# A change to a kernel

A Trainium2 kernel in Tile for eight cores. Each change is traced through the code before it is run; then its result is given, and at the end why.

## The inputs

From the reference program:

~~~python
kernel_name = 'mk_macaron_d1_jaxref_r4_9d2037'
~~~

The reference program's inputs, by name, type and shape, before any split over the cores:

~~~text
L0_attn_resid: bfloat16 [4, 1024, 256]
L0_attn_norm_w: bfloat16 [256]
L0_attn_skip_w: bfloat16 [512, 256]
L0_attn_in_w: bfloat16 [512, 256]
L0_attn_conv_w: bfloat16 [512, 4]
L0_attn_conv_b: bfloat16 [512]
L0_attn_wd1: bfloat16 [64, 512]
L0_attn_wd2: bfloat16 [512, 64]
L0_attn_wd2_b: bfloat16 [512]
L0_attn_wB: bfloat16 [16, 512]
L0_attn_wC: bfloat16 [16, 512]
L0_attn_A_log: bfloat16 [512, 16]
L0_attn_W_D: bfloat16 [512]
L0_attn_out_w: bfloat16 [256, 512]
L0_ffn_cn_w1: bfloat16 [256, 256]
L0_ffn_cn_b1: bfloat16 [256]
L0_ffn_cn_w2: bfloat16 [256, 128]
L0_ffn_cn_b2: bfloat16 [128]
L0_ffn_cn_w3: bfloat16 [128, 64]
L0_ffn_cn_b3: bfloat16 [64]
L0_ffn_cn_w4: bfloat16 [64, 1]
L0_ffn_cn_b4: bfloat16 [1]
L0_ffn_gc_w1: bfloat16 [256, 128]
L0_ffn_gc_b1: bfloat16 [128]
L0_ffn_gc_w2: bfloat16 [128, 64]
L0_ffn_gc_b2: bfloat16 [64]
L0_ffn_gc_w3: bfloat16 [64, 1]
L0_ffn_gc_b3: bfloat16 [1]
L0_ffn_adaptive_range: bfloat16 [1]
~~~

## The kernel

This version passes the check below. Lines that stand in the diff are not repeated here, as marked.

~~~python
import concourse.tile as tile
from concourse import bass, mybir
from concourse.libnrt import ArmIdentity, get_dma_mask_from_physical
from concourse.masks import make_identity
BF = mybir.dt.bfloat16
F32 = mybir.dt.float32
OP = mybir.AluOpType
AF = mybir.ActivationFunctionType
E = mybir.EngineType
GROUP = [list(range(8))]
# ... lines 11 to 18 stand in the diff
    nc = tc.nc
    V, S, G, T, Q = nc.vector, nc.scalar, nc.gpsimd, nc.tensor, nc.sync
    I = lambda k: ins["L0_" + k]
    with (
        tc.sbuf_pool(name="const", bufs=1) as cp,
        tc.sbuf_pool(name="work", bufs=2) as wp,
        tc.psum_pool(name="psum", bufs=1) as pp,
        tc.manual_schedule(engines={E.PE, E.Activation, E.DVE, E.Pool}),
    ):
        def C(shape, dtype, name):
            return cp.tile(shape, dtype, name=name)
        def PS(name, dtype=F32, shape=(128, 512)):
            return pp.tile(list(shape), dtype, name=name, tag="ps", bufs=4)
# ... lines 32 to 53 stand in the diff
        Q.dma_start(out=colb[:, 2:3], in_=I("ffn_gc_b1")[:].unsqueeze(1))
        Q.dma_start(out=colb[0:64, 3:4], in_=I("ffn_gc_b2")[:].unsqueeze(1))
        Q.dma_start(out=colb[:, 4:5], in_=I("ffn_adaptive_range")[:].unsqueeze(0).to_broadcast([128, 1]))
        w3 = load("w3", [128, 64], I("ffn_cn_w3")[:, :])
        w4c = C([65, 2], BF, "w4c")
        Q.dma_start(out=w4c[0:64, 0:1], in_=I("ffn_cn_w4")[:, :])
        Q.dma_start(out=w4c[64:65, 0:1], in_=I("ffn_cn_b4")[:].unsqueeze(0))
        Q.dma_start(out=w4c[0:64, 1:2], in_=I("ffn_gc_w3")[:, :])
        Q.dma_start(out=w4c[64:65, 1:2], in_=I("ffn_gc_b3")[:].unsqueeze(0))
# ... lines 63 to 71 stand in the diff
        Q.dma_start(out=cola[:, 26:30], in_=I("attn_W_D")[:].rearrange("(k p) -> p k", p=128))
        wdc = C([80, 512], BF, "wdc")
        Q.dma_start(out=wdc[0:64, :], in_=I("attn_wd1")[:, :])
        Q.dma_start(out=wdc[64:80, :], in_=I("attn_wC")[:, :])
# ... lines 76 to 82 stand in the diff
        sgn = C([128, 1], F32, "sgn")
        V.memset(sgn[0:64, :], 1.0)
        V.memset(sgn[64:128, :], -1.0)
        epst = C([128, 3], F32, "epst")
        V.memset(epst[:, 0:1], EPS)
        V.memset(epst[:, 1:2], EPS * EPS / (1 + EPS))
# ... lines 89 to 96 stand in the diff
        cmh = C([128, 2, 256], BF, "cmh")
        cmn = C([128, 2, 256], BF, "cmn")
        h3 = [C([65, 256], BF, f"h3{f}") for f in range(2)]
        g2 = C([65, 1], BF, "g2")
        for z in (*h3, g2):
            G.memset(z[64:65, :], 1.0)
# ... lines 103 to 108 stand in the diff
        pz = PS("pz")
        for _ in range(WARM):
            T.matmul(pz[:], zt[:, 0:128], zt[:], start=True, stop=True)
        st = C([128, 4, 6], F32, "st")
        mv = C([128, 4, 2], F32, "mv")
        rs1 = C([128, 4], F32, "rs1")
        xh = C([128, 4, 256], BF, "xh")
        t1 = C([128, 2, 512], BF, "t1")
        xT2 = C([128, 2, 512], BF, "xT2")
        msum1 = C([128, 2], F32, "msum1")
        pm = PS("pm", shape=(128, 2))
        def transp(src, hf):
            tp = PS("tp", BF, (128, 2, 256))
            for k in range(2):
                for q in range(2):
# ... lines 124 to 138 stand in the diff
            for tt in range(4):
                T.matmul(pm[:, k : k + 1], xh[:, tt, k * 128 : (k + 1) * 128], colm[:], start=tt == 0, stop=tt == 3)
        V.tensor_copy(msum1[:], pm[:])
# ... lines 142 to 149 stand in the diff
        gw3r = C([65, 128], BF, "gw3r")
        V.tensor_copy(gw3r[:], w4c[:, 1:2].to_broadcast([65, 128]))
        arf = C([128, 4], F32, "arf")
        V.tensor_scalar(arf[:, 0:1], colf[:, 4:5], sgn[:], None, OP.mult)
# ... lines 154 to 161 stand in the diff
            V.tensor_tensor(cmh[:, j, j * 128 : (j + 1) * 128], cmh[:, j, j * 128 : (j + 1) * 128], idp[:, 0, :], OP.add)
        V.tensor_scalar(cmn[:], cmh[:], -1.0, None, OP.mult)
        def gate(msum, i):
            gm = C([128, 2], BF, f"gm{i}")
            g1 = C([128, 1], BF, f"g1{i}")
            thg = C([128, 1], F32, f"thg{i}")
            off = C([128, 1], F32, f"off{i}")
            def s0():
                mg = C([128, 8, 2], F32, f"mg{i}")
                with tc.collective(replica_groups=GROUP, shared_outs=[mg[:]], sems=1) as cc:
                    inc = cc.remote_dma_broadcast_einops(mg[:], msum[:], remote_sem=cc.sems[0], repeat="R p f -> S p R f")
                    cc.wait_inc(cc.sems[0], inc, acquire=[mg[:]])
                mv4 = mg[:].rearrange("p (a b) f -> p a b f", b=2)
                V.tensor_tensor(gm[:].unsqueeze(1), mv4[:, bass.ds(pair, 1), 0, :], mv4[:, bass.ds(pair, 1), 1, :], OP.add)
            def s1():
                q1 = PS("q1", shape=(128, 1))
                for k in range(2):
                    T.matmul(q1[:], gw1[:, k, :], gm[:, k : k + 1], start=k == 0, stop=k == 1)
                S.activation(g1[:], q1[:], AF.Gelu, bias=gb1c)
            def s2():
                q2 = PS("q2", shape=(64, 1))
                T.matmul(q2[:], gw2[:], g1[:], start=True, stop=True)
                S.activation(g2[0:64, :], q2[:], AF.Gelu, bias=gb2c)
            def s3():
                q3 = PS("q3", shape=(128, 1))
                T.matmul(q3[:], gw3r[:], g2[:], start=True, stop=True)
                S.activation(thg[:], q3[:], AF.Tanh, scale=0.5)
                V.tensor_scalar(off[:], thg[:], arf[:, 2:3], arf[:, 3:4], OP.mult, OP.add)
# ... lines 190 to 216 stand in the diff
                for f in range(2):
                    p2 = PS("p2", shape=(128, 256))
                    for k in range(2):
                        T.matmul(p2[:], w2[:, k, :], h1[f][:, k, :], start=k == 0, stop=k == 1)
                    h2[f] = wp.tile([128, 256], BF, name="h2")
                    S.activation(h2[f][:], p2[:], AF.Gelu, bias=b2c)
                fill(c, 1)
                if c == 0:
                    steps[1]()
                for f in range(2):
                    p3 = PS("p3", shape=(64, 256))
                    T.matmul(p3[:], w3[:], h2[f][:], start=True, stop=True)
                    S.activation(h3[f][0:64, :], p3[:], AF.Gelu, bias=b3c)
                fill(c, 2)
                if c == 0:
                    steps[2]()
                for f in range(2):
                    p4 = PS("p4", shape=(128, 256))
                    T.matmul(p4[:], w4r[:], h3[f][:], start=True, stop=True)
                    th[f] = wp.tile([128, 256], BF, name="th")
# ... lines 237 to 257 stand in the diff
            sq = wp.tile([128, 2, 256], BF, name="sq")
            S.activation(sq[:], d, AF.Square)
            pv = PS("pv", shape=(128, 256))
            for k in range(2):
                T.matmul(pv[:], onesk[:], sq[:, k, :], start=k == 0, stop=k == 1)
            return pv
        def rpow(pv, e, scale=1.0):
            r = wp.tile([128, 256], F32, name="rst", bufs=4)
            S.activation(r[:], pv[:], AF.Abs_reciprocal_sqrt, bias=epst[:, e : e + 1], scale=scale)
            return r
        def bc(ap):
            return ap.unsqueeze(1).to_broadcast([128, 2, 256])
# ... lines 270 to 276 stand in the diff
        wbcT = C([128, 4, 32], BF, "wbcT")
        wdcT = C([128, 4, 80], BF, "wdcT")
# ... lines 279 to 297 stand in the diff
                cola[:, 26:30].unsqueeze(2).to_broadcast([128, 4, 128]),
                OP.mult,
            )
        def prep_wk(i):
            et, kd = i // 2, i % 2
            p = PS("pwk", shape=(128, 4, 128))
            T.matmul(p[:], inw[:, et, kd * 128 : (kd + 1) * 128], cdiag[:, et, :, :], start=True, stop=True)
            V.tensor_scalar(wk[:, kd, :, et * 128 : (et + 1) * 128], p[:], nw[:, kd : kd + 1], None, OP.mult)
        def prep_small():
            p = PS("pwdc", BF, (128, 4, 96))
            for et in range(4):
                T.transpose(p[:, et, 0:80], wdc[:, et * 128 : (et + 1) * 128], ident[0:80, 0:80])
                T.transpose(p[:, et, 80:96], wbr[:, et * 128 : (et + 1) * 128], ident[0:16, 0:16])
            V.tensor_copy(wdcT[:], p[:, :, 0:80])
            V.tensor_copy(wbcT[:, :, 0:16], p[:, :, 80:96])
            V.tensor_copy(wbcT[:, :, 16:32], p[:, :, 64:80])
            p = PS("pwd2", BF, (64, 512))
            for et in range(4):
                T.transpose(p[:, et * 128 : (et + 1) * 128], wd2[:, et, :], ident[:])
            V.tensor_copy(wd2T[:], p[:])
        def prep_skip():
            for kd in range(2):
                p = PS("psk", BF, (128, 4, 128))
                for et in range(4):
                    T.transpose(p[:, et, :], skw[:, et, kd * 128 : (kd + 1) * 128], ident[:])
                V.tensor_scalar(skT[:, kd, :], p[:].rearrange("p a b -> p (a b)"), nw[:, kd : kd + 1], None, OP.mult)
        def prep_out(part):
            if part < 2:
                p = PS("powc", shape=(128, 2, 256))
                for q in range(2):
                    et = part * 2 + q
                    for k in range(2):
                        T.matmul(p[:, q, :], ow[:, k, et * 128 : (et + 1) * 128], cmh[:, k, :], start=k == 0, stop=k == 1)
                S.mul(owc[:, part * 2 : part * 2 + 2, :], p[:], 2.0)
            else:
                k = part - 2
                p = PS("pow", BF, (128, 4, 128))
                for et in range(4):
                    T.transpose(p[:, et, :], ow[:, k, et * 128 : (et + 1) * 128], ident[:])
                S.copy(owT[:, :, k * 128 : (k + 1) * 128], p[:])
        base = C([128, 2, 512], F32, "base")
        pre = C([128, 2, 512], BF, "pre")
        xn = C([128, 2, 516], BF, "xn")
        xa = C([128, 2, 512], BF, "xa")
        halo = C([128, 2, 3], BF, "halo")
# ... lines 343 to 384 stand in the diff
        V.tensor_copy(halo[:], xn[:, :, 513:516])
        with tc.collective(replica_groups=GROUP, shared_outs=[hg[:, 1:9, :]], sems=1) as cc:
            inc = cc.remote_dma_broadcast_einops(hg[:, 1:9, :], halo[:].rearrange("p a b -> p (a b)"), remote_sem=cc.sems[0], repeat="R p f -> S p R f")
# ... lines 388 to 417 stand in the diff
            x_ = C([128, 512], BF, f"xs{et}")
            S.activation(x_[:], pcs[et][:], AF.Silu, bias=cbc[:, et : et + 1])
            xs.append(x_)
        def skip(et):
            pk = PS("pk")
            for kd in range(2):
                T.matmul(pk[:], skT[:, kd, et * 128 : (et + 1) * 128], xn[:, kd, 4:516], start=kd == 0, stop=kd == 1)
            z_ = C([128, 512], BF, f"zs{et}")
            S.activation(z_[:], pk[:], AF.Silu)
            zs.append(z_)
        skip(0)
        prc = PS("prc", shape=(80, 512))
        for et in range(4):
            T.matmul(prc[:], wdcT[:, et, :], xs[et][:], start=et == 0, stop=et == 3)
        rC = C([80, 512], BF, "rC")
        V.tensor_copy(rC[:], prc[:])
        pbt = PS("pbt", shape=(128, 4, 32))
        for tt in range(4):
            for et in range(4):
                T.matmul(pbt[:, tt, :], xs[et][:, tt * 128 : (tt + 1) * 128], wbcT[:, et, :], start=et == 0, stop=et == 3)
        bt2 = C([128, 4, 32, 2], BF, "bt2")
        V.tensor_copy(bt2[:], pbt[:].unsqueeze(3).to_broadcast([128, 4, 32, 2]))
        for et in range(1, 4):
            skip(et)
        delta, uT = [], []
        S.preload_act_table_set("softplus")
        for et in range(4):
            es = slice(et * 128, (et + 1) * 128)
            pd = PS("pd") if et % 2 else PY("pd")
            T.matmul(pd[:], wd2T[:, es], rC[0:64, :], start=True, stop=True)
            dl = C([128, 512], F32, f"delta{et}")
# ... lines 449 to 456 stand in the diff
            G.memset(t_[:], 0.0)
            rcg.append(t_)
        def mkdiag(i, name):
            b_ = C([128, 4, 128], BF, name)
            V.tensor_tensor(
                b_[:].rearrange("p a (b c) -> p a b c", c=2),
                ident[:].rearrange("p (b c) -> p b c", c=2).unsqueeze(1).to_broadcast([128, 4, 64, 2]),
                bt2[:, :, i, :].unsqueeze(2).to_broadcast([128, 4, 64, 2]),
                OP.mult,
            )
            return b_
        bd, cd = {}, {}
        def diags(lo, hi):
            for n in range(lo, hi):
# ... lines 471 to 477 stand in the diff
            pu = PS("pu", BF, (128, 4, 128))
            for tt in range(4):
                T.transpose(pu[:, tt, :], u[:, tt * 128 : (tt + 1) * 128], ident[:])
            ut = C([128, 4, 128], BF, f"uT{et}")
# ... lines 482 to 490 stand in the diff
        with tc.collective(replica_groups=GROUP, shared_outs=[r[:] for r in rcg], sems=len(rcg), stream="carry") as cc:
            def wait_group(g):
                cc.wait_inc(cc.sems[g], MASK_BITS, acquire=[rcg[g][:]])
            for arm in tc.SwitchCoreId([E.Pool], n=128):
                if arm.logical % 2 == 1:
                    cc.wait_entry_barrier(synchronizes=[])
                    wait_group(0)
            def expo(i):
                et, n = divmod(i, 16)
                aa[i] = wp.tile([128, 512], F32, name="a", bufs=5)
                S.activation(aa[i][:], delta[et][:], AF.Exp, scale=nA[:, et, n : n + 1])
            def outer(i):
                et, n = divmod(i, 16)
                pbs[i] = PS("pb")
                for tt in range(4):
                    T.matmul(pbs[i][:, tt * 128 : (tt + 1) * 128], uT[et][:, tt, :], bd[n][:, tt, :], start=True, stop=True)
            def mkcrep(n):
                if n not in ACTN:
                    pcr = PS("pcr")
                    T.matmul(pcr[:], sel[64:80, n, :], rC[64:80, :], start=True, stop=True)
                    S.copy(crep[:, n, :], pcr[:])
            def send(g):
                ck = wp.tile([128, NG], F32, name="ck", bufs=4)
                S.copy(ck[:], hh[g][:, :, 511])
                for arm in tc.SwitchCoreId([E.Pool], n=128):
                    if arm.logical % 2 == 0:
                        peer = ArmIdentity(int(arm) ^ 1, n=128)
                        m = get_dma_mask_from_physical(int(arm), int(peer))
                        cc.remote_dma(
# ... lines 520 to 527 stand in the diff
                if n in ACTN:
                    pht = PS("pht", BF, (128, 4, 128))
                    for tt in range(4):
                        T.transpose(pht[:, tt, :], h[:, tt * 128 : (tt + 1) * 128], ident[:])
                    hts[i] = wp.tile([128, 4, 128], BF, name="ht", bufs=3)
                    S.copy(hts[i][:], pht[:])
                else:
                    gqs[i] = wp.tile([128, 512], BF, name="gq", bufs=4)
                    G.tensor_tensor(gqs[i][:], h, crep[:, n, :], OP.mult)
            def cmul2(i):
                et, n = divmod(i, 16)
                if n in ACTN:
                    for tt in range(4):
                        T.matmul(py[et][:, tt * 128 : (tt + 1) * 128], hts[i][:, tt, :], cd[n][:, tt, :], start=False, stop=n == 15 and tt == 3)
                else:
                    T.matmul(py[et][:], ident[:], gqs[i][:], start=False, stop=n == 15)
            def close(et):
# ... lines 545 to 552 stand in the diff
                outer(i)
                mkcrep(i)
            for i in range(67):
                et, n = divmod(i, 16)
                if i < 64:
                    if n == 0:
                        py[et] = PY("py")
                        T.matmul(py[et][:], wDdiag[:, et, :], xs[et][:], start=True, stop=False)
                    if i % NG == 0:
                        hh[i // NG] = wp.tile([128, NG, 512], BF, name="hq", bufs=5)
                    if i + LA < 64:
                        expo(i + LA)
                    if i + LB < 64:
                        outer(i + LB)
                        if i + LB < 16:
                            mkcrep(i + LB)
# ... lines 569 to 576 stand in the diff
                    if n in ACTN:
# ... lines 578 to 600 stand in the diff
        msum3 = C([128, 2], F32, "msum3")
        V.tensor_tensor(msum3[:], ms4[:, 0, :], ms4[:, 1, :], OP.add)
        V.tensor_scalar(msum3[:], msum3[:], 1.0 / 1024, None, OP.mult)
        out = outs[0][:, :, :].flatten_outer_dims().rearrange("(r h p t) d -> h p r (t d)", h=2, t=2, p=128)
        px = {}
        def toks(ap, q):
# ... lines 607 to 632 stand in the diff
                cc.wait_inc(cc.sems[0], inc, acquire=[ev[:]])
            for h2 in range(2):
                Q.dma_start(out=out[f, :, h2 * 4 : (h2 + 1) * 4], in_=ev[:, h2 * 4 : (h2 + 1) * 4, :])
        steps, off = gate(msum3, 1)
        ffn(t3, steps, off, last2, post2, fill2)
~~~

## The check

Each version is built for the chip and then run in the instruction-level simulator with its race detector on. The run must end, and the outputs must be finite and agree with the reference within bounds. A version can fail by a data race, a semaphore race, a deadlock, NaN or inf, wrong values, a read of memory that it has not written, or a refusal by the build. The simulator fills memory that was never written with NaN and refuses most reads of bytes that still belong to an earlier tile. Tile gives a tile its slot at its first write; tiles of one tag take their slots in the order in which the code first writes them, while other ready work may be reordered; a deadlock over slots is found when the kernel is built. The race detector takes semaphore waits and drains, with what follows from them, as order. Queue order serves between TensorE's matmuls and transposes, except in the row-tile case below; on another engine it does not order a compute instruction's write after an earlier compute instruction's read, whatever the distance. It also counts as data races, when nothing orders them, two engines on one PSUM bank and 32-partition quadrant, reads included; two matmuls from different row tiles of one tiling mode into one bank and quadrant; and two Pool instructions in which different Q7 cores both read or both write the same 16 partitions, the cores being counted from each operand's start partition. A wait on an engine's compute instruction covers its earlier compute instructions. Most reads of SBUF or PSUM bytes last written under another tensor's name are refused, padding included.

## Change 1, to the kernel above

~~~diff
--- before.py
+++ after.py
@@ -11,8 +11,8 @@
 EPS = 1e-5
 MASK_BITS = 1
 NG = 2
-ACTN = (2, 5, 8, 10, 13, 15)
-WARM = 12
+ACTN = (1, 3, 5, 7, 9, 11, 13, 15)
+WARM = 9
 def input_shard_spec():
     return {"L0_attn_resid": (("core_a", "core_b"), "hbm", None)}
 def kernel(tc: tile.TileContext, ins: dict, outs: list) -> None:
@@ -32,22 +32,27 @@
         def PY(name, shape=(128, 512)):
             return pp.tile(list(shape), F32, name=name, tag="py", bufs=2)
         def PO(name, shape):
-            return pp.tile(list(shape), F32, name=name, tag="po", bufs=1)
+            return pp.tile(list(shape), F32, name=name, tag="po", bufs=2)
         xt = C([128, 4, 256], BF, "xt")
         xin = I("attn_resid")[0, :, :].rearrange("(t p) d -> p t d", p=128)
         Q.dma_start(out=xt[:, 0:2, :], in_=xin[:, 0:2, :])
         S.dma_start(out=xt[:, 2:4, :], in_=xin[:, 2:4, :])
-        S.preload_act_table_set("abs_reciprocal_sqrt_and_small")
+        alog = C([128, 4, 16], BF, "alog")
+        S.dma_start(out=alog[:], in_=I("attn_A_log")[:, :].rearrange("(t p) n -> p t n", p=128))
+        S.preload_act_table_set("exp_and_others")
         def load(name, shape, src):
             t = C(shape, BF, name)
             Q.dma_start(out=t[:], in_=src)
             return t
-        colb = C([128, 5], BF, "colb")
+        colb = C([128, 7], BF, "colb")
         V.memset(colb[:], 0.0)
         zt = C([128, 512], BF, "zt")
         V.memset(zt[:], 0.0)
+        cola = C([128, 30], BF, "cola")
+        cwb = cola[:, 0:16].rearrange("p (t k) -> p t k", t=4)
         w1 = load("w1", [128, 2, 256], I("ffn_cn_w1")[:, :].rearrange("(k p) m -> p k m", p=128))
-        b1 = load("b1", [1, 256], I("ffn_cn_b1")[:].unsqueeze(0))
+        Q.dma_start(out=colb[:, 5:7], in_=I("ffn_cn_b1")[:].rearrange("(k p) -> p k", p=128))
+        Q.dma_start(out=cwb, in_=I("attn_conv_w")[:, :].rearrange("(t p) k -> p t k", p=128))
         w2 = load("w2", [128, 2, 128], I("ffn_cn_w2")[:, :].rearrange("(k p) m -> p k m", p=128))
         Q.dma_start(out=colb[:, 0:1], in_=I("ffn_cn_b2")[:].unsqueeze(1))
         Q.dma_start(out=colb[0:64, 1:2], in_=I("ffn_cn_b3")[:].unsqueeze(1))
@@ -63,9 +68,6 @@
         gw1 = load("gw1", [128, 2, 128], I("ffn_gc_w1")[:, :].rearrange("(k p) m -> p k m", p=128))
         gw2 = load("gw2", [128, 64], I("ffn_gc_w2")[:, :])
         inw = load("inw", [128, 4, 256], I("attn_in_w")[:, :].rearrange("(t p) d -> p t d", p=128))
-        cola = C([128, 30], BF, "cola")
-        cwb = cola[:, 0:16].rearrange("p (t k) -> p t k", t=4)
-        Q.dma_start(out=cwb, in_=I("attn_conv_w")[:, :].rearrange("(t p) k -> p t k", p=128))
         Q.dma_start(out=cola[:, 16:18], in_=I("attn_norm_w")[:].rearrange("(k p) -> p k", p=128))
         Q.dma_start(out=cola[:, 18:22], in_=I("attn_conv_b")[:].rearrange("(k p) -> p k", p=128))
         Q.dma_start(out=cola[:, 22:26], in_=I("attn_wd2_b")[:].rearrange("(k p) -> p k", p=128))
@@ -76,7 +78,6 @@
         wbr = load("wbr", [16, 512], I("attn_wB")[:, :])
         wd2 = load("wd2", [128, 4, 64], I("attn_wd2")[:, :].rearrange("(t p) r -> p t r", p=128))
         skw = load("skw", [128, 4, 256], I("attn_skip_w")[:, :].rearrange("(t p) d -> p t d", p=128))
-        alog = load("alog", [128, 4, 16], I("attn_A_log")[:, :].rearrange("(t p) n -> p t n", p=128))
         ow = load("ow", [128, 2, 512], I("attn_out_w")[:, :].rearrange("(k p) e -> p k e", p=128))
         ident = C([128, 128], BF, "ident")
         make_identity(nc, ident[:])
@@ -89,8 +90,6 @@
         V.memset(epst[:, 2:3], EPS / 4)
         colm = C([128, 1], BF, "colm")
         V.memset(colm[:], 1.0 / 1024)
-        onesr = C([1, 256], BF, "onesr")
-        G.memset(onesr[:], 1.0)
         onesk = C([128, 128], BF, "onesk")
         G.memset(onesk[:], 1.0 / 256)
         idp = C([128, 2, 128], BF, "idp")
@@ -103,6 +102,16 @@
         hg = C([128, 9, 6], BF, "hg")
         G.memset(hg[:, 0, :], 0.0)
         G.memset(cmh[:], -0.5 / 256)
+        sel = C([80, 16, 128], BF, "sel")
+        G.tensor_copy(sel[64:80], ident[64:80, 64:80].unsqueeze(2).to_broadcast([16, 16, 128]))
+        cdiag = C([128, 4, 4, 128], BF, "cdiag")
+        for et in range(4):
+            G.tensor_tensor(
+                cdiag[:, et, :, :],
+                ident[:].unsqueeze(1).to_broadcast([128, 4, 128]),
+                cwb[:, et, :].unsqueeze(2).to_broadcast([128, 4, 128]),
+                OP.mult,
+            )
         pid = V.partition_id()
         slot = V.snap((pid % 2) * pid)
         pair = V.snap(pid // 2)
@@ -124,15 +133,23 @@
                     tt = hf * 2 + q
                     T.transpose(tp[:, k, q * 128 : (q + 1) * 128], src[:, tt, k * 128 : (k + 1) * 128], ident[:])
             return tp
+        nA = C([128, 4, 16], F32, "nA")
+        S.activation(nA[:], alog[:], AF.Exp)
+        S.preload_act_table_set("abs_reciprocal_sqrt_and_small")
         tpx = [transp(xt, hf) for hf in range(2)]
+        for tt in range(4):
+            V.bn_stats(st[:, tt, :], xt[:, tt, :])
+            if tt:
+                V.bn_aggr(mv[:, tt - 1, :], st[:, tt - 1, :])
+            if tt == 2:
+                S.activation(rs1[:, 0:2], mv[:, 0:2, 1], AF.Abs_reciprocal_sqrt, bias=epst[:, 0:1])
+        colf = C([128, 7], F32, "colf")
+        V.tensor_copy(colf[:, 4:7], colb[:, 4:7])
+        V.bn_aggr(mv[:, 3, :], st[:, 3, :])
+        S.activation(rs1[:, 2:4], mv[:, 2:4, 1], AF.Abs_reciprocal_sqrt, bias=epst[:, 0:1])
+        for tt in range(4):
+            V.tensor_scalar(xh[:, tt, :], xt[:, tt, :], mv[:, tt, 0:1], rs1[:, tt : tt + 1], OP.subtract, OP.mult)
         for hf in range(2):
-            for tt in (2 * hf, 2 * hf + 1):
-                V.bn_stats(st[:, tt, :], xt[:, tt, :])
-                V.bn_aggr(mv[:, tt, :], st[:, tt, :])
-            S.activation(rs1[:, 2 * hf : 2 * hf + 2], mv[:, 2 * hf : 2 * hf + 2, 1], AF.Abs_reciprocal_sqrt, bias=epst[:, 0:1])
-        for hf in range(2):
-            for tt in (2 * hf, 2 * hf + 1):
-                V.tensor_scalar(xh[:, tt, :], xt[:, tt, :], mv[:, tt, 0:1], rs1[:, tt : tt + 1], OP.subtract, OP.mult)
             tp = transp(xh, hf)
             V.tensor_copy(t1[:, :, hf * 256 : (hf + 1) * 256], tp[:])
         for k in range(2):
@@ -142,8 +159,7 @@
         S.preload_act_table_set("gelu_and_others")
         for hf in range(2):
             S.mul(xT2[:, :, hf * 256 : (hf + 1) * 256], tpx[hf][:], 2.0)
-        colf = C([128, 5], F32, "colf")
-        V.tensor_copy(colf[:], colb[:])
+        V.tensor_copy(colf[:, 0:4], colb[:, 0:4])
         b2c, b3c, gb1c, gb2c = colf[:, 0:1], colf[0:64, 1:2], colf[:, 2:3], colf[0:64, 3:4]
         w4r = C([65, 128], BF, "w4r")
         V.tensor_copy(w4r[:], w4c[:, 0:1].to_broadcast([65, 128]))
@@ -154,8 +170,7 @@
         V.tensor_scalar(arf[:, 1:2], arf[:, 0:1], 0.3, None, OP.mult)
         V.tensor_scalar(arf[:, 2:3], arf[:, 0:1], 0.7, None, OP.mult)
         V.tensor_scalar(arf[:, 3:4], sgn[:], 0.1, None, OP.mult)
-        w1n = C([128, 256], BF, "w1n")
-        V.tensor_scalar(w1n[:], w1[:, 1, :], -1.0, None, OP.mult)
+        G.tensor_scalar(nA[:], nA[:], -1.0, None, OP.mult)
         V.tensor_scalar(idp[:, 0, :], ident[:], 0.5, None, OP.mult)
         V.tensor_scalar(idp[:, 1, :], ident[:], -0.5, None, OP.mult)
         for j in range(2):
@@ -190,27 +205,17 @@
             return [s0, s1, s2, s3], off
         H = [slice(0, 256), slice(256, 512)]
         def ffn(t, steps, off, last, post, fill):
-            p1 = [None, None]
             mm = [None, None]
-            def open1(f, done):
-                p1[f] = PY("p1", (128, 2, 256))
-                for m in range(2):
-                    ms = slice(m * 128, (m + 1) * 128)
-                    T.matmul(p1[f][:, m, :], b1[:, ms], onesr[:], start=m == 0, stop=False)
-                    for k in range(2):
-                        T.matmul(p1[f][:, m, :], w1[:, k, ms], t[:, k, H[f]], start=False, stop=done and m == 1 and k == 1)
-            for f in range(2):
-                open1(f, True)
             for c in range(3):
                 h1, h2, th = {}, {}, {}
                 for f in range(2):
-                    if c:
-                        for m in range(2):
-                            ms = slice(m * 128, (m + 1) * 128)
-                            T.matmul(p1[f][:, m, :], w1[:, 0, ms], mm[f][:, 1, :], start=False, stop=False)
-                            T.matmul(p1[f][:, m, :], w1n[:, ms], mm[f][:, 0, :], start=False, stop=m == 1)
+                    p1 = PY("p1", (128, 2, 256))
                     h1[f] = wp.tile([128, 2, 256], BF, name="h1")
-                    S.activation(h1[f][:], p1[f][:], AF.Gelu)
+                    for m in range(2):
+                        for k in range(2):
+                            T.matmul(p1[:, m, :], w1[:, k, m * 128 : (m + 1) * 128], t[:, k, H[f]], start=k == 0, stop=k == 1)
+                    for m in range(2):
+                        S.activation(h1[f][:, m, :], p1[:, m, :], AF.Gelu, bias=colf[:, 5 + m : 6 + m])
                 if c == 0:
                     steps[0]()
                 fill(c, 0)
@@ -237,21 +242,18 @@
                     S.activation(th[f][:], p4[:], AF.Tanh, scale=0.5)
                     if c == 0 and f == 0:
                         steps[3]()
-                if c < 2:
-                    for f in range(2):
-                        open1(f, False)
                 for f in range(2):
                     cs = wp.tile([128, 256], BF, name="cs")
                     V.tensor_scalar(cs[:], th[f][:], arf[:, 1:2], off[:], OP.mult, OP.add)
                     mm[f] = wp.tile([128, 2, 256], BF, name="mm", bufs=4)
                     V.tensor_tensor(mm[f][:], t[:, :, H[f]], cs[:].unsqueeze(1).to_broadcast([128, 2, 256]), OP.mult)
                     if c == 2:
+                        fill(3, f)
                         last(f, mm[f])
-                if c < 2:
-                    for f in range(2):
+                    else:
                         V.tensor_tensor(t[:, 0, H[f]], t[:, 0, H[f]], mm[f][:, 1, :], OP.add)
                         V.tensor_tensor(t[:, 1, H[f]], t[:, 1, H[f]], mm[f][:, 0, :], OP.subtract)
-                else:
+                if c == 2:
                     for f in range(2):
                         post(f)
         def variance(d):
@@ -270,7 +272,6 @@
         cwf = C([128, 30], F32, "cwf")
         nw = C([128, 2], F32, "nw")
         cbc, dbc = cwf[:, 18:22], cwf[:, 22:26]
-        cdiag = C([128, 4, 4, 128], BF, "cdiag")
         wDdiag = C([128, 4, 128], BF, "wDdiag")
         wk = C([128, 2, 4, 512], BF, "wk")
         skT = C([128, 2, 512], BF, "skT")
@@ -279,19 +280,9 @@
         wd2T = C([64, 512], BF, "wd2T")
         owT = C([128, 4, 256], BF, "owT")
         owc = C([128, 4, 256], BF, "owc")
-        sel = C([80, 16, 128], BF, "sel")
-        nA = C([128, 4, 16], F32, "nA")
         def pool_prep():
             G.tensor_copy(cwf[:], cola[:])
             G.tensor_scalar(nw[:], cwf[:, 16:18], float((1 + EPS) ** -0.5), None, OP.mult)
-            for et in range(4):
-                G.tensor_tensor(
-                    cdiag[:, et, :, :],
-                    ident[:].unsqueeze(1).to_broadcast([128, 4, 128]),
-                    cwb[:, et, :].unsqueeze(2).to_broadcast([128, 4, 128]),
-                    OP.mult,
-                )
-            G.tensor_copy(sel[64:80], ident[64:80, 64:80].unsqueeze(2).to_broadcast([16, 16, 128]))
             G.tensor_tensor(
                 wDdiag[:],
                 ident[:].unsqueeze(1).to_broadcast([128, 4, 128]),
@@ -343,42 +334,42 @@
         hz = C([128, 2, 3], BF, "hz")
         d2 = {}
         def open_d(f):
-            if f == 0:
-                d2["p"] = PO("d2", (128, 2, 2, 256))
-            d = d2["p"]
+            d = d2[f] = PO("d2", (128, 2, 256))
             for k in range(2):
                 ks = slice(k * 128, (k + 1) * 128)
                 for j in range(2):
-                    T.matmul(d[:, f, k, :], cmh[:, j, ks], xT2[:, j, H[f]], start=j == 0 and k == 0, stop=False)
-                    T.matmul(d[:, f, k, :], cmh[:, j, ks], t1[:, j, H[f]], start=False, stop=False)
+                    T.matmul(d[:, k, :], cmh[:, j, ks], xT2[:, j, H[f]], start=j == 0 and k == 0, stop=False)
+                    T.matmul(d[:, k, :], cmh[:, j, ks], t1[:, j, H[f]], start=False, stop=False)
         todo = list(range(8))
         def fill1(c, s):
             if c == 0 and s == 0:
                 pool_prep()
-            if c > 0 or s == 2:
+            if c < 2 or (c, s) == (2, 0):
                 prep_wk(todo.pop(0))
                 if (c, s) == (1, 1):
                     prep_wk(todo.pop(0))
             if c == 2 and s == 0:
                 for f in range(2):
                     G.tensor_tensor(base[:, :, H[f]], xT2[:, :, H[f]], t1[:, :, H[f]], OP.add)
-            if c == 2 and s > 0:
-                open_d(s - 1)
+            if (c, s) == (2, 1):
+                open_d(0)
+            if (c, s) == (3, 0):
+                open_d(1)
         mlast = {}
         def last1(f, m):
-            d = d2["p"]
+            d = d2[f]
             for k in range(2):
                 ks = slice(k * 128, (k + 1) * 128)
-                T.matmul(d[:, f, k, :], cmh[:, 0, ks], m[:, 1, :], start=False, stop=False)
-                T.matmul(d[:, f, k, :], cmn[:, 1, ks], m[:, 0, :], start=False, stop=k == 1)
+                T.matmul(d[:, k, :], cmh[:, 0, ks], m[:, 1, :], start=False, stop=False)
+                T.matmul(d[:, k, :], cmn[:, 1, ks], m[:, 0, :], start=False, stop=k == 1)
             mlast[f] = m
         pvs = {}
         def post1(f):
             if f == 0:
                 S.preload_act_table_set("abs_reciprocal_sqrt_and_small")
-            pv = variance(d2["p"][:, f])
+            pv = variance(d2[f][:])
             s2 = rpow(pv, 1)
-            V.tensor_tensor(xn[:, :, 4 + f * 256 : 260 + f * 256], d2["p"][:, f], bc(s2[:]), OP.mult)
+            V.tensor_tensor(xn[:, :, 4 + f * 256 : 260 + f * 256], d2[f][:], bc(s2[:]), OP.mult)
             pvs[f] = pv
         steps, off = gate(msum1, 0)
         ffn(t1, steps, off, last1, post1, fill1)
@@ -388,30 +379,35 @@
             cc.wait_inc(cc.sems[0], inc, acquire=[hg[:, 1:9, :]])
         for f in range(2):
             r2 = rpow(pvs[f], 2, scale=0.25)
-            V.tensor_tensor(xa[:, :, H[f]], d2["p"][:, f], bc(r2[:]), OP.mult)
+            V.tensor_tensor(xa[:, :, H[f]], d2[f][:], bc(r2[:]), OP.mult)
         for f in range(2):
             m = mlast[f]
             G.tensor_tensor(base[:, 0, H[f]], base[:, 0, H[f]], m[:, 1, :], OP.add)
             G.tensor_tensor(base[:, 1, H[f]], base[:, 1, H[f]], m[:, 0, :], OP.subtract)
             G.tensor_tensor(pre[:, :, H[f]], base[:, :, H[f]], xa[:, :, H[f]], OP.add)
         S.preload_act_table_set("silu_and_others")
+        pcs = [PS("pc0"), PS("pc1"), PY("pc2"), PY("pc3")]
+        def conv(f, et):
+            es = slice(et * 128, (et + 1) * 128)
+            for s in range(4):
+                lo = s if f == 0 else 256
+                for kd in range(2):
+                    T.matmul(
+                        pcs[et][:, lo : (f + 1) * 256], wk[:, kd, 3 - s, es], xn[:, kd, 4 + lo - s : 4 + (f + 1) * 256 - s],
+                        start=f == 0 and s == 0 and kd == 0, stop=False,
+                    )
+        for et in range(4):
+            conv(0, et)
         prep_small()
         prep_skip()
         V.tensor_copy(hz[:], hg[:, bass.ds(slot, 1), :].rearrange("p o (a b) -> p (o a) b", a=2))
-        pcs = [PS("pc0"), PS("pc1"), PY("pc2"), PY("pc3")]
-        for f in range(2):
-            for et in range(4):
-                es = slice(et * 128, (et + 1) * 128)
-                for s in range(4):
-                    lo = s if f == 0 else 256
-                    for kd in range(2):
-                        T.matmul(
-                            pcs[et][:, lo : (f + 1) * 256], wk[:, kd, 3 - s, es], xn[:, kd, 4 + lo - s : 4 + (f + 1) * 256 - s],
-                            start=f == 0 and s == 0 and kd == 0, stop=False,
-                        )
+        for et in range(3):
+            conv(1, et)
         xs, zs = [], []
         for et in range(4):
             es = slice(et * 128, (et + 1) * 128)
+            if et == 1:
+                conv(1, 3)
             for s in range(1, 4):
                 for kd in range(2):
                     T.matmul(pcs[et][:, 0:s], wk[:, kd, 3 - s, es], hz[:, kd, 3 - s : 3], start=False, stop=s == 3 and kd == 1)
@@ -449,8 +445,6 @@
             S.activation(dl[:], pd[:], AF.Softplus, bias=dbc[:, et : et + 1])
             delta.append(dl)
         S.preload_act_table_set("exp_and_others")
-        S.activation(nA[:], alog[:], AF.Exp)
-        S.mul(nA[:], nA[:], -1.0)
         rcg = []
         for g in range(64 // NG):
             t_ = C([128, NG], F32, f"rcg{g}")
@@ -471,7 +465,7 @@
                 bd[n] = mkdiag(n, f"bd{n}")
                 if n in ACTN:
                     cd[n] = mkdiag(16 + n, f"cd{n}")
-        diags(0, 6)
+        diags(0, 4)
         def mku(et):
             u = wp.tile([128, 512], BF, name="u")
             V.tensor_tensor(u[:], delta[et][:], xs[et][:], OP.mult)
@@ -482,9 +476,9 @@
             (V.tensor_copy if et == 0 else S.copy)(ut[:], pu[:])
             uT.append(ut)
         mku(0)
-        diags(6, 16)
+        diags(4, 6)
         crep = C([128, 16, 512], BF, "crep")
-        pd3 = PO("pd3", (128, 2, 512))
+        pd3 = [PO("pd3", (128, 2, 256)) for _ in range(2)]
         NGR = 64 // NG
         yz, py, aa, pbs, hh, hts, gqs = [], {}, {}, {}, {}, {}, {}
         LA, LB = 3, 2
@@ -520,8 +514,10 @@
                             rcg[g][:], ck[:], remote_sem=cc.sems[g], pid=peer.pa.pnc,
                             routing_id=peer.pa.rid, dma_engine_mask=m & -m,
                         )
-                    elif g + 1 < NGR:
-                        wait_group(g + 1)
+            def arrive(g):
+                for arm in tc.SwitchCoreId([E.Pool], n=128):
+                    if arm.logical % 2 == 1:
+                        wait_group(g)
             def cmul1(i):
                 et, n = divmod(i, 16)
                 h = hh[i // NG][:, i % NG, :]
@@ -545,8 +541,9 @@
                 y_ = C([128, 512], BF, f"yz{et}")
                 V.tensor_tensor(y_[:], py[et][:], zs[et][:], OP.mult)
                 yz.append(y_)
-                for k in range(2):
-                    T.matmul(pd3[:, k, :], owc[:, et, k * 128 : (k + 1) * 128], y_[:], start=False, stop=et == 3)
+                for f in range(2):
+                    for k in range(2):
+                        T.matmul(pd3[f][:, k, :], owc[:, et, k * 128 : (k + 1) * 128], y_[:, H[f]], start=False, stop=et == 3 and k == 1)
             for i in range(LA):
                 expo(i)
             for i in range(LB):
@@ -569,8 +566,8 @@
                     V.tensor_tensor_scan(hh[i // NG][:, i % NG, :], aa.pop(i)[:], pbs.pop(i)[:], rcg[i // NG][:, i % NG : i % NG + 1], OP.mult, OP.add)
                 if 0 <= i - 3 < 64:
                     cmul2(i - 3)
-                    if (i - 3) % 16 == 15:
-                        close((i - 3) // 16)
+                if i - 5 >= 0 and (i - 5) % 16 == 15 or i == 66:
+                    close((i - 4) // 16)
                 if i < 64 and i % NG == NG - 1:
                     send(i // NG)
                 if i < 64:
@@ -578,23 +575,28 @@
                         pass
                     else:
                         cmul1(i)
+                if i % NG == NG - 2 and i // NG + 1 < NGR:
+                    arrive(i // NG + 1)
+                if et == 0 and n < 10:
+                    diags(n + 6, n + 7)
                 if 0 <= i - 1 < 64 and (i - 1) % 16 in ACTN:
                     cmul1(i - 1)
                 if i < 48 and n == 8:
                     mku(et + 1)
-                if i in (9, 11, 13, 14):
-                    prep_out((9, 11, 13, 14).index(i))
+                if i in (16, 17, 18, 19):
+                    prep_out((16, 17, 18, 19).index(i))
                 if i == 15:
-                    for k in range(2):
-                        for j in range(2):
-                            T.matmul(pd3[:, k, :], cmh[:, j, k * 128 : (k + 1) * 128], pre[:, j, :], start=j == 0, stop=False)
+                    for f in range(2):
+                        for k in range(2):
+                            for j in range(2):
+                                T.matmul(pd3[f][:, k, :], cmh[:, j, k * 128 : (k + 1) * 128], pre[:, j, H[f]], start=j == 0 and k == 0, stop=False)
         S.preload_act_table_set("abs_reciprocal_sqrt_and_small")
         t3 = C([128, 2, 512], BF, "t3")
         ms4 = C([128, 2, 2], F32, "ms4")
         for f in range(2):
-            pv = variance(pd3[:, :, H[f]])
+            pv = variance(pd3[f][:])
             r3 = rpow(pv, 0)
-            V.tensor_tensor(t3[:, :, H[f]], pd3[:, :, H[f]], bc(r3[:]), OP.mult)
+            V.tensor_tensor(t3[:, :, H[f]], pd3[f][:], bc(r3[:]), OP.mult)
         S.preload_act_table_set("gelu_and_others")
         for f in range(2):
             V.tensor_reduce(ms4[:, f, :], t3[:, :, H[f]], mybir.AxisListType.X, OP.add)
@@ -607,26 +609,25 @@
             return ap.rearrange("p (a b) -> p b a", b=2)[:, q, :]
         def fill2(c, s):
             if c == 2 and s > 0:
-                if s == 1:
-                    px["p"] = PO("px", (128, 2, 2, 256))
                 for f in (s - 1,):
+                    px[f] = PO("px", (128, 2, 256))
                     for q in range(2):
                         for et in range(4):
-                            T.matmul(px["p"][:, f, q, :], toks(yz[et][:, H[f]], q), owT[:, et, :], start=et == 0 and q == 0, stop=False)
+                            T.matmul(px[f][:, q, :], toks(yz[et][:, H[f]], q), owT[:, et, :], start=et == 0 and q == 0, stop=False)
                         for k in range(2):
                             ks = slice(k * 128, (k + 1) * 128)
-                            T.matmul(px["p"][:, f, q, ks], toks(pre[:, k, H[f]], q), idp[:, 0, :], start=False, stop=False)
-                            T.matmul(px["p"][:, f, q, ks], toks(t3[:, k, H[f]], q), idp[:, 0, :], start=False, stop=False)
+                            T.matmul(px[f][:, q, ks], toks(pre[:, k, H[f]], q), idp[:, 0, :], start=False, stop=False)
+                            T.matmul(px[f][:, q, ks], toks(t3[:, k, H[f]], q), idp[:, 0, :], start=False, stop=False)
         def last2(f, m):
-            p = px["p"]
+            p = px[f]
             for q in range(2):
-                T.matmul(p[:, f, q, 0:128], toks(m[:, 1, :], q), idp[:, 0, :], start=False, stop=False)
-                T.matmul(p[:, f, q, 128:256], toks(m[:, 0, :], q), idp[:, 1, :], start=False, stop=q == 1)
+                T.matmul(p[:, q, 0:128], toks(m[:, 1, :], q), idp[:, 0, :], start=False, stop=False)
+                T.matmul(p[:, q, 128:256], toks(m[:, 0, :], q), idp[:, 1, :], start=False, stop=q == 1)
         def post2(f):
-            p = px["p"]
+            p = px[f]
             ob = C([128, 2, 256], BF, f"ob{f}")
-            V.tensor_copy(ob[:, 0, :], p[:, f, 0, :])
-            S.copy(ob[:, 1, :], p[:, f, 1, :])
+            V.tensor_copy(ob[:, 0, :], p[:, 0, :])
+            S.copy(ob[:, 1, :], p[:, 1, :])
             ev = C([128, 8, 512], BF, f"ev{f}")
             with tc.collective(replica_groups=GROUP, shared_outs=[ev[:]], sems=1) as cc:
                 inc = cc.remote_dma_broadcast_einops(ev[:], ob[:].rearrange("p a b -> p (a b)"), remote_sem=cc.sems[0], repeat="R p f -> S p R f")
~~~

### Trace

1. Hunks in diff order.
 - Constants: `ACTN` becomes the odd n, `WARM` 9.
 - `PO` gets `bufs=2`, one-bank tiles. `alog` moves early to the S queue. `colb` is [128, 7] with `b1` in columns 5:7. `cola`/`cwb` load early.
 - `b1`, `onesr` and `w1n` go. `sel` and `cdiag` move to the start of Pool work.
 - `nA` is computed early, negated on Pool. The statistics are reordered. `colf` is filled in two pieces.
 - `ffn` recomputes `p1` in tag `py` every trip, and adds `fill(3, f)`.
 - `d2`, `pd3` and `px` become pairs in tag `po`.
 - The convolution is split around `prep_small`/`prep_skip`.
 - Main loop: `diags` spread out, `arrive` split from `send`, `close` moved, `prep_out` at 16..19.

2. PSUM space. Before, `po` was one tile of 2*2*256 fp32 = 4 KiB, two banks; now it is two tiles of 2*256 fp32 = 2 KiB, one bank each. With `ps` 4 and `py` 2 the sum is still 8 banks.

3. Early statistics. At tt=2 `V.bn_aggr(mv[:, tt - 1, :], ...)` has filled mv[1], and tt=1 filled mv[0], before `S.activation(rs1[:, 0:2], mv[:, 0:2, 1], ...)`. mv[3] is aggregated before `rs1[:, 2:4]`. `ps` slots go pz, tpx0, tpx1, tp0, then tp1 in pz's slot, and pm after a release. Nothing waits on a later reader here.

4. Are the moved constants written before use? `colf[:, 4:7]` copies the range and both `b1` columns, and `colf[:, 0:4]` is copied before `ffn`. All 30 columns of `cola` have a DMA. `nA` is written by ACT, negated by `G.tensor_scalar`, and read by `expo` much later. Pool touches SBUF only. No remaining printed line names `b1`, `onesr` or `w1n`.

5. `sel` on Pool reads `ident[64:80]`, while `cdiag` reads all of `ident`. The Trainium skill's GPSIMD page warns that consecutive Pool instructions are no barrier between Q7 cores, so the writes of `make_identity` need a wait before the `sel` copy; that read-after-write is a tile dependency for which the framework generates a semaphore. For the read against read pair the waits are not visible in the printed lines, so that question stays open.

6. `ffn`. For each f, m=0 gets k=0 with start, k=1 with stop; then m=1 starts. That start clears bits over the whole bank, not data, and m=0 is already complete, so both halves hold good sums when the two Gelus read them. The bias `colf[:, 5 + m : 6 + m]` is [128, 1] fp32. `t` is updated for c=0 and 1 after `mm[f]` is formed from the old value. Sound.

7. `fill1` pops: (0,0), (0,1), (0,2), (1,0), (1,1) twice, (1,2), (2,0): eight, and `todo` has eight. `open_d(0)` comes at (2,1) and `open_d(1)` at (3,0), each before its `last1`. Each opens its own bank with one start. `pd3` takes the `po` slots at i=15, after the `xa` reads of `d2`; `px` follows the `t3` reads.

8. Convolution. pc0, pc1 hold two `ps` slots, pc2, pc3 both `py` slots. `conv(0, et)` starts the bank; `conv(1, et)` writes columns 256:512 whose bits are clear and so overwrites first. `conv(1, 3)` is issued at et=1, before the et=3 closing matmuls. pwdc, pwd2 and the two psk tiles pass through the other two slots once the `pvs` are read. No cycle.

9. `diags`: 0..5 exist before the loop. At i=0 the loop makes 6, at i=9 it makes 15. `outer(i + 2)` at i=4 needs bd[6], and at i=13 bd[15]. Both exist. `arrive(i // 2 + 1)` runs at even i: group 1 at i=0, group 31 at i=60; the scan of group 1 starts at i=2. `prep_out` at i=16, 17 fills `owc` before i=20.

10. Which index does the moved `close` receive? The condition is `if i - 5 >= 0 and (i - 5) % 16 == 15 or i == 66:` and the call is `close((i - 4) // 16)`. First trip: i-5 = 15 gives i=20, and (20-4)//16 = 1. Next i=36: 32//16 = 2. Next i=52: 48//16 = 3. Last i=66: 62//16 = 3. So the calls are 1, 2, 3, 3. `close(0)` never runs, and `close(3)` runs twice.

11. Is anything closed too early? At i=20 `py[1]` was opened at i=16 and only `cmul2(16)` and `cmul2(17)` have been issued. `V.tensor_tensor(y_[:], py[et][:], zs[et][:], OP.mult)` therefore reads a partial sum of two of sixteen states. Channel block 0 never reaches `pd3` and block 3 is added twice. If the kernel ran on a chip, the values would be wrong.

12. Does the second `close(3)` get that far? It allocates `y_ = C([128, 512], BF, f"yz{et}")`, so the name is `yz3` both times, in pool `const` with `bufs=1`. `C` serves every constant from one call site, and they coexist only because the name sets the tag; same name means one shared slot. The first `yz3` is written at i=52 and appended as yz[2]. The second is to be written at i=66 and is yz[3].

13. When is the first `yz3` released? Its last reader is in `fill2`: `T.matmul(px[f][:, q, :], toks(yz[et][:, H[f]], q), ...)` for et in 0..3, with et=2 naming it. That is in the second `ffn`, long after i=66. The second write on DVE at i=66 must wait for that read. On PE, the `pd3` matmuls of the second `close(3)` read the second `y_` and precede `fill2` in the manual order. So DVE waits on a PE instruction that stands behind a PE instruction waiting on DVE.

14. Could reordering break the cycle? `tc.manual_schedule` names PE and DVE, so their order is as written. Beyond that, `fill2` reads `t3`, which comes from `pd3`, which is completed by matmuls reading the second `y_`. The data dependency alone closes the cycle.

15. Does `py` add a cycle? `py[2]` at i=32 takes the slot of `py[0]`, whose accessors are only PE matmuls, so it is released without `close(0)`. The cycle is only at `yz3`.

16. Weighing. The index slip is certain on every schedule. It yields wrong sums, but also two live tiles in the single slot of `yz3`, and a slot deadlock is found when the kernel is built, before any value is compared. The open Pool question of step 5 is only possible and would show later. The forecast is a deadlock at build.

Verdict before the run: it deadlocks (chance of passing: 2 in 100).

### Result

The version deadlocked.

~~~text
concourse.bass_interp.DeadlockException: Deadlock detected!
Tile yz3_6270 (needed by I-6271, InstTensorTensor from kernel.py::542) is waiting for a slot of tag 'yz3' (without tag= or offset=, a tile's tag is its name) of pool 'const' (bufs=1); all of that tag's slots are held by yz3_5364.
If the tiles on a line above must be live at the same time, raise bufs= for their tag or give some of them another tag.
Core 0, ins I-6272, InstMatmult from kernel.py::546 deadlocked waiting for instruction I-6271, InstTensorTensor from kernel.py::542 to complete in instruction I-6272
Core 0, ins I-6273, InstMatmult from kernel.py::546 deadlocked waiting for instruction I-6271, InstTensorTensor from kernel.py::542 to complete in instruction I-6273
Core 0, ins I-6273, InstMatmult from kernel.py::546 deadlocked waiting for instruction I-6272, InstMatmult from kernel.py::546 to start in instruction I-6273
Core 0, ins I-6274, InstMatmult from kernel.py::546 deadlocked waiting for instruction I-6273, InstMatmult from kernel.py::546 to start in instruction I-6274
Core 0, ins I-6280, InstActivation from kernel.py::261 deadlocked waiting for instruction I-6273, InstMatmult from kernel.py::546 to complete in instruction I-6280
Core 0, ins I-6280, InstActivation from kernel.py::261 deadlocked waiting for instruction I-6272, InstMatmult from kernel.py::546 to complete in instruction I-6280
Core 0, ins I-6282, InstMatmult from kernel.py::264 deadlocked waiting for instructi
~~~

## Trying a fix

Steps 10, 12 and 13 found this: yz3_6270, needed by I-6271, is the second close(3)'s y_, and yz3_5364, from i=52, holds the single slot. I-6272 to I-6274 wait behind it. The index must subtract 5, matching its condition, to give 0, 1, 2, 3.

~~~diff
--- before.py
+++ after.py
@@ -568,5 +568,5 @@
                     cmul2(i - 3)
                 if i - 5 >= 0 and (i - 5) % 16 == 15 or i == 66:
-                    close((i - 4) // 16)
+                    close((i - 5) // 16)
                 if i < 64 and i % NG == NG - 1:
                     send(i // NG)
~~~

The calls at i=20, 36, 52 and 66 become close(0) to close(3), so each yz tile has its own tag and each py is complete: cmul2(15) comes at i=18 and cmul2(63) earlier in trip 66. py[2] at i=32 now also waits for the close(0) read at i=20, which is earlier. owc and pd3 are ready by i=20. The deadlock may have hidden a Pool race around sel and cdiag, or one in arrive; neither looks likely. Chance of passing: 83 in 100.

The patched version passed the check.

The run confirms that calls 0 to 3 build and pass the whole check; the patched version was not run on a chip. The patch cures the fault and gives up nothing of the change: the delayed `close` stays. "The index must subtract 5" is too strong: testing `i - 4` in the condition too would also give 0 to 3, the first three one trip earlier and the last still at i=66.

## Why change 1 failed

The deciding rule comes from the message and the code: a tile without `tag=` or `offset=` has its name as its tag, and in pool `const` with `bufs=1` a second tile of that name waits until the first has had its last use. Before the change, `(i - 3) % 16 == 15` and `close((i - 3) // 16)` used one offset, so each block's name came up once.

On a chip. The build stops while the instructions are being ordered, so no program exists and nothing reaches a chip.

The trace in hindsight. The forecast was right. One sentence in step 14 is too strong: data alone does not close the cycle, since the matmuls that read `yz[2]` do not read `t3`. The written PE order holds them behind the second `close(3)`, as does the `po` slot that `px` takes over from `pd3`. Step 10 decided it; steps 12 and 13 supplied the slot and the cycle. Step 11's wrong values were not run, since the build stops first; the patched version lacks that fault, as the same line was repaired. Step 5 left open a question about waits it could not see. The failing run does not reach that question, but the patched version keeps those Pool lines, so the check accepts them there, which settles nothing about the chip.

To carry over. When a change delays a per-block call inside a software-pipelined loop, evaluate the new index at every firing trip, the special last one included, and check that each block comes out exactly once; where the index names a tile in a one-slot pool, a repeat can deadlock the build.
